# A change to a kernel

A Trainium2 kernel in raw Bass. Each change is traced through the code before it is run; then its result is given, and at the end why.

## The inputs

From the reference program:

~~~python
kernel_name = 'mk_seq_preln_d1_jaxref_r4_a8d051'
~~~

The reference program's inputs, by name, type and shape:

~~~text
L0_attn_x: float32 [4, 2048, 256]
L0_attn_ln_g: float32 [256]
L0_attn_ln_b: float32 [256]
L0_attn_h1_w1: float32 [256, 1024]
L0_attn_h1_b1: float32 [1024]
L0_attn_h1_w2: float32 [1024, 256]
L0_attn_h1_b2: float32 [256]
L0_attn_h2_w1: float32 [256, 1024]
L0_attn_h2_b1: float32 [1024]
L0_attn_h2_w2: float32 [1024, 256]
L0_attn_h2_b2: float32 [256]
L0_attn_fm_w1: float32 [256, 1024]
L0_attn_fm_b1: float32 [1024]
L0_attn_fm_w2: float32 [1024, 256]
L0_attn_fm_b2: float32 [256]
L0_ffn_routing_W: float32 [8, 256]
L0_ffn_expert_bias: float32 [8]
L0_ffn_sW1: float32 [256, 128]
L0_ffn_sb1: float32 [128]
L0_ffn_sW2: float32 [128, 256]
L0_ffn_sb2: float32 [256]
L0_ffn_rW1: float32 [8, 256, 128]
L0_ffn_rb1: float32 [8, 128]
L0_ffn_rW2: float32 [8, 128, 256]
L0_ffn_rb2: float32 [8, 256]
~~~

## The kernel

This version passes the check below. Parts that the changes do not touch are left out, as marked.

~~~python
from contextlib import ExitStack
import concourse.bass as bass
from concourse import mybir
F32 = mybir.dt.float32
F32R = mybir.dt.float32r
U32 = mybir.dt.uint32
ALU = mybir.AluOpType
ACT = mybir.ActivationFunctionType
P = 128
TOKENS_PER_BLOCK = 512
TILES = TOKENS_PER_BLOCK // P
CHUNK_TILES = 2
CHUNKS = TILES // CHUNK_TILES
EPS = 1e-5
def bass_preln_layer(nc, x, ln_g, ln_b, h1_w1, h1_b1, h1_w2, h1_b2, h2_w1, h2_b1, h2_w2, h2_b2,
                     fm_w1, fm_b1, fm_w2, fm_b2, routing_W, expert_bias, sW1, sb1, sW2, sb2,
                     rW1, rb1, rW2, rb2, out):
    batches, seq, D = x.shape
    DI = h1_w1.shape[1]
    NBLK = batches * seq // TOKENS_PER_BLOCK
    BLOCKS_PER_BATCH = seq // TOKENS_PER_BLOCK
    KD = D // P
    NH = DI // P
    EXPERTS = routing_W.shape[0]
    UNITS = EXPERTS + 1
# ... lines 26 to 29 left out
    x2_dram = nc.dram_tensor("x2_between_phases", (P, NBLK * TILES, D), F32, kind="Internal").ap()
    KB = 1024
    base = ((nc.sbuf_base + 31) // 32) * 32
    class Region:
        def __init__(self, at):
            self.at = at
        def put(self, name, shape, dt=F32):
            t = nc.alloc_sbuf_tensor_at(name, shape, dt, offset=self.at)
            n = 4
            for s in shape[1:]:
                n *= s
            self.at += (n + 31) // 32 * 32
            assert self.at <= nc.sbuf_usable_end, (name, self.at)
            return t
    with ExitStack() as ctx:
        def sem(name):
            return ctx.enter_context(nc.semaphore(name))
# ... lines 47 to 49 left out
        C_HALF, C_QUARTER, C_INVN, C_EPS, C_NEGHALF = (consts[:, j, :] for j in range(5))
# ... lines 51 to 53 left out
        ROW = dict(h2_b1=0, h1_b1=NH, fm_b1=2 * NH, h2_b2=3 * NH, h1_b2=3 * NH + KD, rb1=3 * NH + 2 * KD)
        ROW["sb1"] = ROW["rb1"] + EXPERTS
        ROW["routing"] = ROW["sb1"] + 1
        NROWS = ROW["routing"] + KD * EXPERTS
        cols = common.put("cols", [P, NROWS])
        def col(name, k=0):
            return cols[:, ROW[name] + k:ROW[name] + k + 1]
        phase_base = common.at
        r1 = Region(phase_base)
        W = {}
# ... lines 64 to 71 left out
        QT = [qreg.put(f"QT_{p_}", [P, KD, T4], F32R) for p_ in ("hi", "lo")]
        ntok = [r1.put(f"ntok_{p_}", [P, TILES, D], F32R) for p_ in ("hi", "lo")]
        KT = [r1.put(f"KT_{p_}", [P, KD, T4], F32R) for p_ in ("hi", "lo")]
# ... lines 75 to 86 left out
        G = [r1.put(f"G_{p_}", [P, 3, T4], F32R) for p_ in ("hi", "lo")]
# ... lines 88 to 90 left out
        SP_ = [r1.put(f"S_{p_}", [P, CHUNKS, 384], F32R) for p_ in ("hi", "lo")]
# ... lines 92 to 125 left out
        H = [r3.put(f"H_{p_}", [P, 3, T4], F32R) for p_ in ("hi", "lo")]
# ... lines 127 to 150 left out
        XT = [XT0, XT1]
        cfT = [cfT0, cfT1]
        bank = [ctx.enter_context(nc.psum_tensor(f"bank{j}", [P, 512], F32)) for j in range(8)]
        upB, A, B, M = bank[0:2], bank[2:4], bank[4:6], bank[6:8]
        up3, CB, Y, M1 = bank[0:3], bank[3:5], bank[5:7], bank[7]
        def tok2(b):
            return b[:, :].rearrange("p (t d) -> p t d", t=2)
# ... lines 158 to 169 left out
        def mm(o, lhsT, rhs, start=False, stop=False):
            return nc.tensor.matmul(o, lhsT, rhs, start=start, stop=stop, skip_group_check=True)
        def mm3(o, w, v, ws, vs, start=False, stop=False):
            mm(o, w[1][ws], v[0][vs], start=start)
            mm(o, w[0][ws], v[1][vs])
            return mm(o, w[0][ws], v[0][vs], stop=stop)
        HU = 2 * NH
        FU = 3 * NH
        def unit_base(i):
            return 0 if isinstance(i, int) and i == 0 else i * FU - NH
        def off(i):
            return 0 if isinstance(i, int) and i == 0 else 1
        MLP = ("h2", "h1", "fm")
        B1 = ("h2_b1", "h1_b1", "fm_b1")
        LAG = 3
        routing_cols = cols[:, ROW["routing"]:NROWS].rearrange("p (k e) -> p k e", k=KD)
        W2 = {(mlp, w): (W[mlp, w, "hi"], W[mlp, w, "lo"]) for mlp in MLP for w in (1, 2)}
        def zero_or_state(i):
            if isinstance(i, int):
                return 0 if i % BLOCKS_PER_BATCH == 0 else 1
            return (((i % BLOCKS_PER_BATCH) + 3) >> 2).with_bounds(min_val=0, max_val=1)
        def one(i):
            return bass.ds(i, 1) if not isinstance(i, int) else slice(i, i + 1)
        def par(i):
            return one(i % 2)
        BIAS_LO = 32
        ROUTE = 18
        LAST = UNITS - LAG
        def at_parity(q, even, odd):
            return m[odd] if q else m[even]
        def routing_bank(b, j):
            return A[j] if is_first(b) else M1
        def x2_of(b):
            slot = b % 4
            return x2[:, one(slot if isinstance(b, int) else slot.with_bounds(min_val=0, max_val=3)), :, :]\
                .rearrange("p o t d -> p (o t) d")
        def pairs(eng, body):
            body(0, 0, 2)
            with eng.Fori(0, NBLK // 2 - 2) as j:
                body(2 * j + 1, 1, 2)
                body(2 * j + 2, 0, 2)
            for b in range(NBLK - 3, NBLK):
                body(b, b % 2, min(2, NBLK - 1 - b))
        def is_first(b):
            return isinstance(b, int) and b == 0
        def half_count(b, q):
            return (b - q) // 2 + 1 if isinstance(b, int) else ((b - q) >> 1) + 1
        with nc.Block() as block:
            @block.sync
            def _(sp):
                def load(b, q):
                    sp.dma_start(x2_of(b), x2_dram[:, bass.ds(b * TILES, TILES), :])\
                      .then_inc(at_parity(q, "m_ldx_even", "m_ldx_odd"), 16)
                def store(b, q):
                    sp.wait_ge(m["m_yout"], 2 * (b + 1))
                    sp.wait_ge(m["m_whi"], 1)
                    sp.dma_start(out_tok[:, bass.ds(b * TILES, TILES), :], y[q][:, :, :])\
                      .then_inc(at_parity(q, "m_out_even", "m_out_odd"), 16)
                def store_then_load(b, q):
                    store(b, q)
                    load(b + 3, 1 - q)
# ... lines 231 to 245 left out
                def load_x(i):
                    sp.wait_ge(s["x_used"], i)
                    sp.wait_ge(s["x_used"], 1)
                    sp.dma_start(xin[:, :, :], x_tok[:, bass.ds(i * TILES, TILES), :]).then_inc(s["ld_x"], 16)
                def store_x2(i):
                    sp.wait_ge(s["x2_ready"], 2 * (i + 1) + 2)
                    sp.wait_ge(s["x2_ready"], 1)
                    sp.dma_start(x2_dram[:, bass.ds(i * TILES, TILES), :],
                                 resid[:, par(i), :, :].rearrange("p o t d -> p (o t) d")).then_inc(s["fb2_st_x2"], 16)
                load_x(1)
                with sp.Fori(1, NBLK - 1) as i:
                    load_x(i + 1)
                    store_x2(i - 1)
                sp.wait_ge(s["down_done"], unit_base(NBLK - 1) + HU)
                for k in range(KD):
                    sp.dma_start(e1_32[:, k, 0:EXPERTS, :], rW1[:, k * P:(k + 1) * P, :].rearrange("e p h -> p e h"))\
# ... lines 262 to 290 left out
            def _(pool):
# ... lines 292 to 304 left out
                def rstd(st, w, stat_sem, stat_count, done, done_before):
# ... lines 306 to 312 left out
                    for o, a, b, op in ((w[0], w[2], C_HALF, ALU.mult), (w[5], w[3], w[3], ALU.mult),
# ... lines 314 to 318 left out
                        k += 1
                def x2_rstd(b):
                    rstd(stats2, lnw2, m["m_stats"], TILES * (b + 1), m["m_rstd"], 10 * b)
                def act_pow(b):
                    pool.wait_ge(m["m_r"], ROUTE * b + 13)
                    g.tensor_tensor(rt[:, 8, :, :], rt[:, 6, :, :], half8[:, :, :], ALU.pow).then_inc(m["m_act"], 1)
                gB3 = gB[:, :].unsqueeze(1).to_broadcast([P, TILES, D])
                bB3 = bB[:, :].unsqueeze(1).to_broadcast([P, TILES, D])
                def norm_n(i):
                    rstd(stats, lnw, s["a_stats"], 8 * i + 4, s["a_rstd"], 20 * i)
                    rstd(stats, lnw, s["a_stats"], 8 * i + 8, s["a_rstd"], 20 * i + 10)
                    if isinstance(i, int) and i == 0:
                        return
                    pool.wait_ge(s["a_norm"], 2 * TILES * (i + 1))
                    g.tensor_tensor(n32[:, :, :], n32[:, :, :], gB3, ALU.mult).then_inc(s["a_out"], 1)
                    pool.wait_ge(s["a_out"], 2 * i + 1)
                    g.tensor_tensor(n32[:, :, :], n32[:, :, :], bB3, ALU.add).then_inc(s["a_out"], 1)
                def norm_t(i):
                    rstd(stats, lnw, s["e_stats"], 8 * i + 4, s["e_rstd"], 20 * i)
                    rstd(stats, lnw, s["e_stats"], 8 * i + 8, s["e_rstd"], 20 * i + 10)
                    if isinstance(i, int) and i == NBLK - 1:
                        return
                    pool.wait_ge(s["e_norm"], 2 * TILES * (i + 1))
                    g.tensor_tensor(work[:, :, :], work[:, :, :], gB3, ALU.mult).then_inc(s["e_out"], 1)
                    pool.wait_ge(s["e_out"], 2 * i + 1)
                    g.tensor_tensor(work[:, :, :], work[:, :, :], bB3, ALU.add).then_inc(s["e_out"], 1)
# ... lines 345 to 348 left out
                with pool.Fori(1, NBLK - 1) as i:
                    norm_n(i + 1)
                    norm_t(i)
                pool.wait_ge(s["down_done"], unit_base(NBLK - 1) + HU)
                g.memset(bias32[:, :], 0.0).then_inc(m["m_pool"], 1)
                g.memset(sel[:, :, :].bitcast(F32), 0.0).then_inc(m["m_pool"], 1)
# ... lines 355 to 357 left out
                for half in range(2):
                    pool.wait_ge(m["m_pool"], 3 + EXPERTS + half)
                    g.affine_select(out=sel[:, :, :], in_=sel[:, :, :].bitcast(F32), compare_op=ALU.not_equal,
                                    fill=1.0, base=-EXPERTS * half, pattern=[[-1, EXPERTS], [0, P]],
                                    channel_multiplier=1).then_inc(m["m_pool"], 1)
                pool.wait_ge(s["delta_ready"], 2 * NBLK)
                g.memset(cfx[:, :, :], 0.0).then_inc(m["m_pool"], 1)
                pool.wait_ge(m["m_pool"], 14)
                for r in (0, BIAS_LO):
                    g.memset(cfx[:, :, r + 2 * EXPERTS:r + 2 * EXPERTS + 1], 1.0).then_inc(m["m_pool"], 1)
                norm_t(NBLK - 1)
                x2_rstd(0)
                act_pow(0)
                x2_rstd(1)
                def turn(b, q, ahead):
                    if ahead >= 1:
                        act_pow(b + 1)
                    if ahead >= 2:
                        x2_rstd(b + 2)
                pairs(pool, turn)
            @block.scalar
            def _(act):
                a = nc.scalar
                def hi_weights(key):
                    act.wait_ge(s[f"ld_{key[0]}w{key[1]}"], 16)
                    if key == ("fm", 1):
                        act.wait_ge(s["w_lo"], 4)
                    a.copy(W[key[0], key[1], "hi"][:, :, :], stage[key][:, :, :]).then_inc(s["w_hi"], 1)
                def unit(i, u, j, ht, slot_off, between=None):
                    U = unit_base(i) + u
                    slot = (slot_off + u) % 3
                    known_first = isinstance(i, int) and i == 0
                    act.wait_ge(s["up_ready"], U + 1)
                    if not (known_first and u < 3):
# ... lines 392 to 400 left out
                def hi_T(dst, banks, ps, hi, before):
                    for k in range(KD):
                        act.wait_ge(s[ps], before + k + 1)
                        a.copy(dst[0][:, k, :], banks[k][:, :]).then_inc(s[hi], 1)
                def nT_hi(i):
                    hi_T(nT, A, "nT_ps", "nT_hi", 2 * i)
                    a.copy(ntok[0][:, :, :], n32[:, :, :]).then_inc(s["ntok_hi"], 1)
                def state_hi(c, i):
                    if c == 0:
                        if not (isinstance(i, int) and i == 0):
                            act.wait_ge(s["state_add"], 2 * i)
                            act.wait_ge(s["qs_done"], 2 * i - 1)
                        src = state[:, one(zero_or_state(i)), :]
                    else:
                        act.wait_ge(s["state_add"], 2 * i + 1)
                        if not (isinstance(i, int) and i == 0):
                            act.wait_ge(s["qs_done"], 2 * i)
                        src = state[:, 1:2, :]
                    a.copy(St[c][0][:, :], src.rearrange("p o n -> p (o n)")).then_inc(s["state_hi"], 1)
                def next_units(i):
                    for u in range(LAG):
                        unit(i, u, 0, u, off(i))
                def h_part(i):
                    first = isinstance(i, int) and i == 0
                    for u in range(LAG, HU):
                        unit(i, u, u // NH, u % NH, off(i))
                        if u == 9 and not first:
                            hi_T(n2T, M, "n2T_ps", "n2T_hi", 2 * (i - 1))
                        if first and u in (8, 9):
                            hi_weights(("fm", u - 7))
                        if u == 10:
                            for f in range(KD):
                                if f == 0:
                                    act.wait_ge(s["k_ready"], i + 1)
                                else:
                                    act.wait_ge(s["down_done"], unit_base(i) + NH)
                                a.activation(KT32[:, f, :], A[f][:, :], ACT.Identity,
                                             bias=col("h2_b2", f)).then_inc(s["k_f32"], 1)
                                a.activation(KT[0][:, f, :], A[f][:, :], ACT.Identity,
                                             bias=col("h2_b2", f)).then_inc(s["k_hi"], 1)
                        if u == 13:
                            if first:
                                act.wait_ge(s["w_lo"], 6)
                            for h in range(2):
                                act.wait_ge(s["ktok_ps"], 2 * i + h + 1)
                                a.copy(Ktok[0][:, 2 * h:2 * h + 2, :], tok2(M[h])).then_inc(s["ktok_hi"], 1)
                def fm_units(i, lo_, hi_, base):
                    for v_ in range(lo_, hi_):
                        q_first = (lambda: QT_hi(i, 0)) if base == HU and v_ == LAG - 1 else None
                        unit(i, base + v_, 2, v_, 1, q_first)
                def QT_hi(i, f):
                    if f == 0:
                        act.wait_ge(s["q_ready"], i + 1)
                    else:
                        act.wait_ge(s["down_done"], unit_base(i) + HU)
                    a.activation(QT[0][:, f, :], B[f][:, :], ACT.Identity,
                                 bias=col("h1_b2", f)).then_inc(s["q_hi"], 1)
                def attention(i, last):
                    if isinstance(i, int) and i == 0:
                        QT_hi(i, 0)
                    QT_hi(i, 1)
# ... lines 462 to 470 left out
                    if not last:
                        nT_hi(i + 1)
                def XT_hi(b, q, k):
                    act.wait_ge(m["m_T_ps"], 2 * b + k + 1)
                    a.copy(XT[q][0][:, k, :], routing_bank(b, k)[:, :]).then_inc(m["m_T_hi"], 1)
                def softplus_tables(b):
                    a.preload_act_table_set("natural_log_exp_and_others")
                    act.wait_ge(m["m_r"], ROUTE * b + 4)
                    a.activation(rt[:, 3, :, :], rt[:, 2, :, :], ACT.Exp, scale=-1.0).then_inc(m["m_exp"], 1)
                    act.wait_ge(m["m_r"], ROUTE * b + 5)
                    a.activation(rt[:, 5, :, :], rt[:, 4, :, :], ACT.Ln).then_inc(m["m_ln"], 1)
                def cfT_out(b, q):
                    act.wait_ge(m["m_cfT_ps"], b + 1)
                    a.copy(cfT[q][:, :], routing_bank(b, 1)[:, :]).then_inc(m["m_cfT"], 1)
# ... lines 485 to 512 left out
                act.wait_ge(m["m_out_odd"], 16)
                act.wait_ge(m["m_out_even"], 16)
                a.copy(eW1[0][:, :, :, :], e1_32[:, :, :, :]).then_inc(m["m_whi"], 1)
                a.copy(eW2[0][:, :, :], e2_32[:, :, :]).then_inc(m["m_whi"], 1)
                a.copy(biasR[:, :], bias32[:, :]).then_inc(m["m_whi"], 1)
                hi_T(n2T, M, "n2T_ps", "n2T_hi", 2 * last)
                fm_units(NBLK, 0, 2, 0)
                for k in range(KD):
                    XT_hi(0, 0, k)
                fm_units(NBLK, 2, 4, 0)
                softplus_tables(0)
                fm_units(NBLK, 4, NH, 0)
                def turn(b, q, ahead):
                    first = is_first(b)
                    late = 2 * int(first)
                    cfT_out(b, q)
                    for u in range(UNITS):
                        U = UNITS * b + u
                        slot, two = u % 3, (q + u) % 2
                        bias = col("rb1", u) if u < EXPERTS else col("sb1")
                        act.wait_ge(m["m_up"], U + 1)
                        if not (first and u < 2):
                            act.wait_ge(m["m_split"], U - 1)
                        a.activation(s32[:, two, :], up3[slot][:, :], ACT.Silu, bias=bias).then_inc(m["m_silu"], 1)
                        if not (first and u < 3):
                            act.wait_ge(m["m_down"], U - 2)
                        if u < EXPERTS:
                            act.wait_ge(m["m_mult"], EXPERTS * b + u + 1)
                            a.copy(H[0][:, slot, :], h32[:, two, :]).then_inc(m["m_hhi"], 1)
                        else:
                            a.activation(H[0][:, slot, :], up3[slot][:, :], ACT.Silu, bias=bias)\
                             .then_inc(m["m_hhi"], 1)
                        if ahead >= 1:
                            if u - late in (0, 1):
                                XT_hi(b + 1, 1 - q, u - late)
                            if u - late == 2:
                                softplus_tables(b + 1)
                pairs(act, turn)
            @block.vector
            def _(dve):
                v = nc.vector
                def lo(dst, src, hi):
                    return v.tensor_tensor(dst, src, hi.bitcast(F32), ALU.subtract)
                def lo_weights(key, before):
                    dve.wait_ge(s["w_hi"], before + 1)
                    lo(W[key[0], key[1], "lo"][:, :, :], stage[key][:, :, :],
                       W[key[0], key[1], "hi"][:, :, :]).then_inc(s["w_lo"], 1)
                def lo_T(dst, banks, hi, lo_, before):
                    for k in range(KD):
                        dve.wait_ge(s[hi], before + k + 1)
                        lo(dst[1][:, k, :], banks[k][:, :], dst[0][:, k, :]).then_inc(s[lo_], 1)
                def nT_lo(i):
                    lo_T(nT, A, "nT_hi", "nT_lo", 2 * i)
                    dve.wait_ge(s["ntok_hi"], i + 1)
                    lo(ntok[1][:, :, :], n32[:, :, :], ntok[0][:, :, :]).then_inc(s["ntok_lo"], 1)
                def row_stats(buf, done):
                    for t in range(TILES):
                        v.bn_stats(stats[:, t, :], buf[:, t, :]).then_inc(done, 1)
                def normalise(dst, src, done):
                    for t in range(TILES):
                        v.tensor_scalar(dst[:, t, :], src[:, t, :], lnw[:, 0, t:t + 1], lnw[:, 1, t:t + 1],
                                        ALU.subtract, ALU.mult).then_inc(done, 1)
                def scale_shift(buf, at_sem, at_count, norm_sem, norm_count, done, done_before):
                    dve.wait_ge(at_sem, at_count)
                    dve.wait_ge(norm_sem, norm_count)
                    v.tensor_tensor(buf[:, :, :], buf[:, :, :], gB[:, :].unsqueeze(1).to_broadcast([P, TILES, D]),
                                    ALU.mult).then_inc(done, 1)
                    dve.wait_ge(done, done_before + 1)
                    v.tensor_tensor(buf[:, :, :], buf[:, :, :], bB[:, :].unsqueeze(1).to_broadcast([P, TILES, D]),
                                    ALU.add).then_inc(done, 1)
                def xa_of(i):
                    return xa[:, par(i), :, :].rearrange("p o t d -> p (o t) d")
                def resid_of(i):
                    return resid[:, par(i), :, :].rearrange("p o t d -> p (o t) d")
                def a_step(i, step):
                    if step == 0:
                        dve.wait_ge(s["ld_x"], 16 * (i + 1))
                        row_stats(xin, s["a_stats"])
                    elif step == 1:
                        dve.wait_ge(s["a_rstd"], 20 * i + 10)
                        normalise(xa_of(i), xin, s["a_norm"])
                    elif step == 2:
                        dve.wait_ge(s["a_norm"], 2 * TILES * i + TILES)
                        v.tensor_copy(touch1[:, :], lnw[:, 0, :])
                        row_stats(xa_of(i), s["a_stats"])
                    else:
                        dve.wait_ge(s["a_rstd"], 20 * i + 20)
                        normalise(n32, xa_of(i), s["a_norm"])
                def residual(i):
                    dve.wait_ge(s["fb2_st_x2"], 16 if isinstance(i, int) and i == 0 else 16 * i)
                    v.tensor_tensor(resid_of(i), xin[:, :, :], xa_of(i), ALU.add).then_inc(s["x_used"], 1)
                    dve.wait_ge(s["x_used"], i + 1)
                    v.tensor_tensor(resid_of(i), resid_of(i), fb2B[:, :].unsqueeze(1).to_broadcast([P, TILES, D]),
                                    ALU.add).then_inc(s["resid_set"], 1)
                def unit(i, u, slot_off):
                    U = unit_base(i) + u
                    slot = (slot_off + u) % 3
                    dve.wait_ge(s["gelu_done"], U + 1)
                    lo(G[1][:, slot, :], G32[:, u % 2, :], G[0][:, slot, :]).then_inc(s["split_ready"], 1)
                def e_step(i, step):
                    w3 = work[:, :, :]
                    if step == 0:
                        dve.wait_ge(s["t_gelu"], 2 * i + 2)
                        row_stats(work, s["e_stats"])
                    elif step == 1:
                        dve.wait_ge(s["e_rstd"], 20 * i + 10)
                        normalise(work, work, s["e_norm"])
                    elif step == 2:
                        dve.wait_ge(s["e_norm"], 2 * TILES * i + TILES)
                        v.tensor_tensor(w3, w3, gB[:, :].unsqueeze(1).to_broadcast([P, TILES, D]),
# ... lines 623 to 635 left out
                def state_lo(c, i):
                    dve.wait_ge(s["state_hi"], 2 * i + c + 1)
                    src = state[:, one(zero_or_state(i)), :] if c == 0 else state[:, 1:2, :]
                    lo(St[c][1][:, :], src.rearrange("p o n -> p (o n)"), St[c][0][:, :]).then_inc(s["state_lo"], 1)
                def add_delta(c, i):
                    dve.wait_ge(s["delta_ready"], 2 * i + c + 1)
                    src = state[:, one(zero_or_state(i)), :] if c == 0 else state[:, 1:2, :]
                    dve.wait_ge(s["state_lo"], 2 * i + c + 1)
                    v.tensor_tensor(state[:, 1, :], M[c][:, :], src.rearrange("p o n -> p (o n)"),
                                    ALU.add).then_inc(s["state_add"], 1)
                def next_units(i):
                    for u in range(LAG):
                        unit(i, u, off(i))
# ... lines 649 to 671 left out
                def QT_lo(i, f):
                    dve.wait_ge(s["q_hi"], 2 * i + f + 1)
                    v.scalar_tensor_tensor(out=QT[1][:, f, :], in0=B[f][:, :], scalar=col("h1_b2", f),
                                           in1=QT[0][:, f, :].bitcast(F32), op0=ALU.add,
                                           op1=ALU.subtract).then_inc(s["q_lo"], 1)
                def attention(i, last):
# ... lines 678 to 694 left out
                    if not last:
                        state_lo(0, i + 1)
                        nT_lo(i + 1)
                def x2_out(i, units):
                    r = resid_of(i)
                    dve.wait_ge(s["resid_set"], i + 1)
                    for h in range(2):
                        if h == 0:
                            dve.wait_ge(s["f_ready"], i + 1)
                        else:
                            dve.wait_ge(s["down_done"], units)
                        v.tensor_tensor(r[:, 2 * h:2 * h + 2, :], tok2(B[h]), r[:, 2 * h:2 * h + 2, :],
                                        ALU.add).then_inc(s["x2_ready"], 1)
                def fm_units(i, lo_, hi_, base, e_block=None):
                    for v_ in range(lo_, hi_):
                        if base == HU and v_ == LAG - 1:
                            QT_lo(i, 0)
                        unit(i, base + v_, 1)
                        if e_block is not None and v_ > LAG:
                            e_step(e_block, v_ - LAG - 1)
                def x2_stats(b, q):
                    dve.wait_ge(at_parity(q, "m_ldx_even", "m_ldx_odd"), 16 * half_count(b, q))
                    v.tensor_copy(touch[:, 0:4], ident[:, 0:4])
                    for t in range(TILES):
                        v.bn_stats(stats2[:, t, :], x2_of(b)[:, t, :]).then_inc(m["m_stats"], 1)
                def x2_normalise(b):
                    dve.wait_ge(m["m_rstd"], 10 * (b + 1))
                    if not is_first(b):
                        dve.wait_ge(m["m_T_ps"], 2 * b)
                    for t in range(TILES):
                        v.tensor_scalar(xn[:, t, :], x2_of(b)[:, t, :], lnw2[:, 0, t:t + 1], lnw2[:, 1, t:t + 1],
                                        ALU.subtract, ALU.mult).then_inc(m["m_norm"], 1)
                def XT_lo(b, q, k):
                    dve.wait_ge(m["m_T_hi"], 2 * b + k + 1)
                    lo(XT[q][1][:, k, :], routing_bank(b, k)[:, :], XT[q][0][:, k, :]).then_inc(m["m_T_lo"], 1)
                def r_step(b, k):
                    dve.wait_ge(m["m_r"], ROUTE * b + k)
                R = [rt[:, j, :, :] for j in range(11)]
                def softplus_start(b):
                    lg = routing_bank(b, 0)[:, 0:TILES * 2 * EXPERTS].rearrange("p (t e) -> p t e", t=TILES)
                    r = m["m_r"]
                    dve.wait_ge(m["m_lg_ps"], b + 1)
                    v.tensor_tensor(R[0], lg[:, :, EXPERTS:2 * EXPERTS],
                                    ebB[:, :].unsqueeze(1).to_broadcast([P, TILES, EXPERTS]), ALU.add).then_inc(r, 1)
                    r_step(b, 1)
                    v.tensor_tensor(R[1], lg[:, :, 0:EXPERTS], R[0], ALU.add).then_inc(r, 1)
                    r_step(b, 2)
                    v.tensor_scalar(R[0], R[1], -1.0, None, ALU.mult).then_inc(r, 1)
                    r_step(b, 3)
                    v.tensor_tensor(R[2], R[1], R[0], ALU.max).then_inc(r, 1)
                    dve.wait_ge(m["m_exp"], b + 1)
                    v.tensor_scalar(R[4], R[3], 1.0, None, ALU.add).then_inc(r, 1)
                def softplus_end(b):
                    r = m["m_r"]
                    r_step(b, 5)
                    v.tensor_scalar(R[0], R[4], -1.0, None, ALU.add).then_inc(r, 1)
                    r_step(b, 6)
                    v.tensor_scalar(R[7], R[0], 1e-30, None, ALU.max).then_inc(r, 1)
                    r_step(b, 7)
                    v.reciprocal(R[9], R[7]).then_inc(r, 1)
                    v.scalar_tensor_tensor(out=R[0], in0=R[0], scalar=0.0, in1=R[3], op0=ALU.is_equal,
                                           op1=ALU.mult).then_inc(r, 1)
                    r_step(b, 9)
                    v.tensor_tensor(R[9], R[9], R[3], ALU.mult).then_inc(r, 1)
                    v.scalar_tensor_tensor(out=R[0], in0=R[1], scalar=0.0, in1=R[0], op0=ALU.max,
                                           op1=ALU.add).then_inc(r, 1)
                    r_step(b, 11)
                    dve.wait_ge(m["m_ln"], b + 1)
                    v.tensor_tensor(R[6], R[5], R[9], ALU.mult).then_inc(r, 1)
                    r_step(b, 12)
                    v.tensor_tensor(R[6], R[6], R[0], ALU.add).then_inc(r, 1)
                def select(b):
                    r = m["m_r"]
                    v.tensor_copy(touch[:, 0:4], R[1][:, :, 0])
                    for t in range(TILES):
                        mx = v.max(top8[:, t, :], R[1][:, t, :])
                    mx.then_inc(r, 1)
                    r_step(b, 14)
                    v.tensor_copy(touch[:, 4:8], top8[:, :, 0])
                    for t in range(TILES):
                        mx = v.max_index(topi[:, t, :], top8[:, t, :], R[1][:, t, :])
                    mx.then_inc(r, 1)
                    r_step(b, 15)
                    v.tensor_copy(topf[:, :, 0:2], topi[:, :, 0:2]).then_inc(r, 1)
                    r_step(b, 16)
                    io = iota[:, :].unsqueeze(1).to_broadcast([P, TILES, EXPERTS])
                    v.tensor_tensor(R[10], io, topf[:, :, 0:1].to_broadcast([P, TILES, EXPERTS]), ALU.is_equal)
                    v.tensor_tensor(R[2], io, topf[:, :, 1:2].to_broadcast([P, TILES, EXPERTS]),
                                    ALU.is_equal).then_inc(r, 1)
                    r_step(b, 17)
                    v.tensor_tensor(R[10], R[10], R[2], ALU.add).then_inc(r, 1)
                def combine(b):
                    dve.wait_ge(m["m_act"], b + 1)
                    r_step(b, ROUTE)
                    v.tensor_tensor(R[7], R[10], R[8], ALU.mult).then_inc(m["m_cf"], 1)
                    dve.wait_ge(m["m_cf"], 2 * b + 1)
                    if not is_first(b):
                        dve.wait_ge(m["m_cfT_ps"], b)
                    v.tensor_copy(cfh[:, :, :], R[7]).then_inc(m["m_cf"], 1)
                    dve.wait_ge(m["m_cf"], 2 * b + 2)
                    for r in (0, BIAS_LO):
                        v.tensor_copy(cfx[:, :, r:r + EXPERTS], cfh[:, :, :].bitcast(F32))
                        last = lo(cfx[:, :, r + EXPERTS:r + 2 * EXPERTS], R[7], cfh[:, :, :])
                    last.then_inc(m["m_cfx"], 1)
                def output(b, q):
                    if not is_first(b):
                        dve.wait_ge(at_parity(q, "m_out_even", "m_out_odd"), 16 * half_count(b, q))
                    for h in range(2):
                        dve.wait_ge(m["m_y"], 2 * b + h + 1)
                        v.tensor_tensor(y[q][:, 2 * h:2 * h + 2, :], tok2(Y[h]), x2_of(b)[:, 2 * h:2 * h + 2, :],
                                        ALU.add).then_inc(m["m_yout"], 1)
# ... lines 806 to 826 left out
                with dve.Fori(1, NBLK - 1) as i:
# ... lines 828 to 831 left out
                    next_units(i + 1)
                    x2_out(i - 1, unit_base(i + 1))
                last = NBLK - 1
                h_part(last, True)
                fm_units(last, 0, LAG, HU)
                attention(last, True)
                for v_ in range(LAG, NH):
                    unit(last, HU + v_, 1)
                    for step in ((0,), (1,), (2, 3), (4,), (5,))[v_ - LAG]:
                        e_step(last, step)
                    if v_ == LAG + 3:
                        x2_stats(0, 0)
                scale_shift(work, s["ld_const"], 16 * 2, s["e_norm"], 2 * TILES * NBLK, s["e_out"], 2 * last)
                lo_T(n2T, M, "n2T_hi", "n2T_lo", 2 * last)
                x2_out(last - 1, unit_base(NBLK))
                x2_normalise(0)
                dve.wait_ge(m["m_whi"], 1)
                lo(rw[:, :, EXPERTS:2 * EXPERTS], routing_cols, rw[:, :, 0:EXPERTS]).then_inc(m["m_wlo"], 1)
                fm_units(NBLK, 0, 2, 0)
                for k in range(KD):
                    XT_lo(0, 0, k)
                fm_units(NBLK, 2, 3, 0)
                softplus_start(0)
                dve.wait_ge(m["m_whi"], 4)
                lo(eW1[1][:, :, :, :].rearrange("p k e h -> p (k e h)"), e1_32[:, :, :, :].rearrange("p k e h -> p (k e h)"),
                   eW1[0][:, :, :, :].rearrange("p k e h -> p (k e h)")).then_inc(m["m_wlo"], 1)
                fm_units(NBLK, 3, 4, 0)
                softplus_end(0)
                select(0)
                fm_units(NBLK, 4, 5, 0)
                lo(eW2[1][:, :, :], e2_32[:, :, :], eW2[0][:, :, :]).then_inc(m["m_wlo"], 1)
                low = slice(BIAS_LO, 2 * BIAS_LO)
                lo(biasR[low, :], bias32[low, :], biasR[low, :]).then_inc(m["m_wlo"], 1)
                fm_units(NBLK, 5, 6, 0)
                x2_stats(1, 1)
                fm_units(NBLK, 6, 7, 0)
                dve.wait_ge(m["m_pool"], 16)
                combine(0)
                fm_units(NBLK, 7, NH, 0)
                x2_normalise(1)
                def turn(b, q, ahead):
                    late = 2 * int(is_first(b))
                    if is_first(b):
                        x2_out(NBLK - 1, unit_base(NBLK) + NH)
                    for u in range(UNITS):
                        U = UNITS * b + u
                        slot, two = u % 3, (q + u) % 2
                        if u < EXPERTS:
                            dve.wait_ge(m["m_silu"], U + 1)
                            dve.wait_ge(m["m_cfb"], EXPERTS * b + u + 1)
                            v.tensor_tensor(h32[:, two, :], CB[u % 2][:, :], s32[:, two, :],
                                            ALU.mult).then_inc(m["m_mult"], 1)
                        if not is_first(b) and u == LAG - 1:
                            output(b - 1, 1 - q)
                        if ahead >= 1 and u == 6 + late // 2:
                            combine(b + 1)
                        dve.wait_ge(m["m_hhi"], U + 1)
                        lo(H[1][:, slot, :], (h32 if u < EXPERTS else s32)[:, two, :],
                           H[0][:, slot, :]).then_inc(m["m_split"], 1)
                        if ahead >= 1:
                            if u - late in (0, 1):
                                XT_lo(b + 1, 1 - q, u - late)
                            if u - late == 2:
                                softplus_start(b + 1)
                            if u - late == 3:
                                softplus_end(b + 1)
                            if u - late == 4:
                                select(b + 1)
                        if ahead >= 2:
                            if u == 5:
                                x2_stats(b + 2, q)
                            if u == 7:
                                x2_normalise(b + 2)
                pairs(dve, turn)
                output(NBLK - 1, 1)
            @block.tensor
            def _(pe):
                t_ = nc.tensor
                def up(i, u, j, ht, src):
                    U = unit_base(i) + u
                    first = isinstance(i, int) and i == 0
                    if not (first and u < 2):
                        pe.wait_ge(s["gelu_done"], U - 1)
                    b = upB[u % 2]
                    w = W2[MLP[j], 1]
                    for k in range(KD):
                        last = mm3(b[:, :], w, src, (slice(None), k, slice(ht * P, ht * P + P)),
                                   (slice(None), k, slice(None)), start=(k == 0), stop=(k == KD - 1))
                    last.then_inc(s["up_ready"], 1)
                def down_rows(i, u, ht, slot_off):
                    pe.wait_ge(s["split_ready"], unit_base(i) + u + 1)
                    slot = (slot_off + u) % 3
                    for t in range(TILES):
                        last = mm3(tok2(B[t // 2])[:, t % 2, :], G, W2["fm", 2],
                                   (slice(None), slot, slice(t * P, t * P + P)), (slice(None), ht, slice(None)),
                                   start=(ht == 0 and t % 2 == 0), stop=(ht == NH - 1))
                        if ht == NH - 1 and t % 2 == 1 and t < TILES - 1:
                            last.then_inc(s["f_ready"], 1)
                    return last
                def transposes(src_tile, banks, ps):
                    for k in range(KD):
                        for t in range(TILES):
                            last = t_.transpose(banks[k][:, t * P:(t + 1) * P], src_tile[:, t, k * P:(k + 1) * P],
                                                ident[:, :])
                        last.then_inc(s[ps], 1)
                def T_nT(i):
                    pe.wait_ge(s["a_out"], 2 * i + 2)
                    if not (isinstance(i, int) and i == 0):
                        pe.wait_ge(s["s_masked"], 4 * i)
                    transposes(n32, A, "nT_ps")
                def T_n2T(i):
                    pe.wait_ge(s["e_out"], 2 * i + 2)
                    transposes(work, M, "n2T_ps")
                def down_h(i, u, o):
                    j = u // NH
                    ht = u % NH
                    acc, ready = ((A, "k_ready"), (B, "q_ready"))[j]
                    if ht == 0 and not (isinstance(i, int) and i == 0):
                        if j == 0:
                            pe.wait_ge(s["t_gelu"], 2 * i)
                        else:
                            pe.wait_ge(s["x2_ready"], 2 * i)
                    pe.wait_ge(s["split_ready"], unit_base(i) + u + 1)
                    slot = (o + u) % 3
                    w = W2[MLP[j], 2]
# ... lines 957 to 963 left out
                def down(i, u):
                    if u < HU:
                        down_h(i, u, off(i))
                        return
                    if u == HU:
                        pe.wait_ge(s["q_lo"], 2 * i + 2)
                    down_rows(i, u, u - HU, 1).then_inc(s["down_done"], 1)
                def next_units(i, has_fm):
                    pe.wait_ge(s["nT_lo"], 2 * (i + 1))
                    for u in range(LAG):
                        up(i, u, 0, u, nT)
                        if has_fm:
                            down(i - 1, FU - LAG + u)
                def h_part(i):
                    first = isinstance(i, int) and i == 0
                    for u in range(LAG, HU):
                        if first and u in (3, 8, 11):
                            pe.wait_ge(s["w_lo"], {3: 2, 8: 3, 11: 4}[u])
                        up(i, u, u // NH, u % NH, nT)
                        down(i, u - LAG)
                        if u == 9 and not first:
                            T_n2T(i - 1)
                        if u == 13:
                            pe.wait_ge(s["k_f32"], 2 * i + 2)
                            if not first:
                                pe.wait_ge(s["n2T_lo"], 2 * i)
                            for h in range(2):
# ... lines 991 to 1032 left out
                        T_nT(i + 1)
                def fm_units(i, lo_, hi_):
                    if lo_ == 0:
                        pe.wait_ge(s["n2T_lo"], 2 * i)
                    for v_ in range(lo_, hi_):
                        up(i, HU + v_, 2, v_, n2T)
                        down(i, HU + v_ - LAG)
                def T_X(b, k):
                    if k == 0:
                        pe.wait_ge(m["m_norm"], TILES * (b + 1))
                        if is_first(b):
                            pe.wait_ge(s["s_masked"], 4 * NBLK)
                        else:
                            pe.wait_ge(m["m_cfT"], b)
                    elif not is_first(b):
                        pe.wait_ge(m["m_T_lo"], 2 * b + 1)
                    for t in range(TILES):
                        last = nc.tensor.transpose(routing_bank(b, k)[:, t * P:(t + 1) * P], xn[:, t, k * P:(k + 1) * P],
                                                   ident[:, :])
                    last.then_inc(m["m_T_ps"], 1)
                def logits(b, q):
                    pe.wait_ge(m["m_T_lo"], 2 * (b + 1))
                    E2 = 2 * EXPERTS
                    for t in range(TILES):
                        for k in range(KD):
                            for part in (1, 0):
                                last = mm(routing_bank(b, 0)[:, t * E2:(t + 1) * E2], XT[q][part][:, k, t * P:(t + 1) * P],
                                          rw[:, k, :], start=(t == 0 and k == 0 and part == 1),
                                          stop=(k == KD - 1 and part == 0))
                    last.then_inc(m["m_lg_ps"], 1)
                def T_cf(b):
                    pe.wait_ge(m["m_cfx"], b + 1)
                    for t in range(TILES):
                        last = nc.tensor.transpose(routing_bank(b, 1)[:, t * P:(t + 1) * P], cfx[:, t, :], ident[:, :])
                    last.then_inc(m["m_cfT_ps"], 1)
                def expert_up(b, q, u):
                    U = UNITS * b + u
                    if not (is_first(b) and u < 3):
                        pe.wait_ge(m["m_hhi"], U - 2)
                    elif u < 2:
                        pe.wait_ge(s["gelu_done"], unit_base(NBLK) + NH - 1 + u)
                    for k in range(KD):
                        last = mm3(up3[u % 3][:, :], eW1, XT[q], (slice(None), k, u, slice(None)),
                                   (slice(None), k, slice(None)), start=(k == 0), stop=(k == KD - 1))
                    last.then_inc(m["m_up"], 1)
                def spread(b, q, u):
                    if u == 0:
                        pe.wait_ge(m["m_cfT"], b + 1)
                    if not (is_first(b) and u < 2):
                        pe.wait_ge(m["m_mult"], EXPERTS * b + u - 1)
                    elif u == 1:
                        pe.wait_ge(s["x2_ready"], 2 * NBLK + 1)
                    mm(CB[u % 2][:, :], sel[:, u, :], cfT[q][:, :], start=True, stop=True).then_inc(m["m_cfb"], 1)
                def expert_down(b, u):
                    pe.wait_ge(m["m_split"], UNITS * b + u + 1)
                    for t in range(TILES):
                        if u == 0 and t % 2 == 0 and not is_first(b):
                            pe.wait_ge(m["m_yout"], 2 * b - 1 + t // 2)
                        elif u == 0 and t == 0:
                            pe.wait_ge(m["m_wlo"], 4)
                            pe.wait_ge(s["x2_ready"], 2 * NBLK + 2)
                        last = mm3(tok2(Y[t // 2])[:, t % 2, :], H, eW2, (slice(None), u % 3, slice(t * P, t * P + P)),
                                   (slice(None), u, slice(None)), start=(u == 0 and t % 2 == 0))
                    last.then_inc(m["m_down"], 1)
                def biases(b, q):
                    rows = slice(0, 2 * BIAS_LO)
                    for t in range(TILES):
                        last = mm(tok2(Y[t // 2])[:, t % 2, :], cfT[q][rows, t * P:(t + 1) * P], biasR[rows, :],
                                  stop=True)
                        if t % 2 == 1:
                            last.then_inc(m["m_y"], 1)
# ... lines 1104 to 1130 left out
                for v_ in range(NH + LAG):
                    if v_ < NH:
                        up(NBLK, v_, 2, v_, n2T)
                    else:
                        if v_ == NH:
                            pe.wait_ge(m["m_wlo"], 2)
                        expert_up(0, 0, v_ - NH)
                    if v_ >= LAG:
                        if v_ == LAG:
                            pe.wait_ge(s["x2_ready"], 2 * NBLK)
                        down_rows(NBLK, v_ - LAG, v_ - LAG, 1).then_inc(s["down_done"], 1)
                    if v_ == 1:
                        T_X(0, 0)
                        T_X(0, 1)
                    if v_ == 2:
                        pe.wait_ge(m["m_wlo"], 1)
                        logits(0, 0)
                    if v_ == NH + 1:
                        T_cf(0)
                spread(0, 0, 0)
                def turn(b, q, ahead):
                    first = is_first(b)
                    late = 2 * int(first)
                    for u in range(UNITS):
                        lead_in = first and u < LAG
                        if not lead_in:
                            expert_up(b, q, u)
                        if u == 0 and not first:
                            expert_down(b - 1, LAST)
                            spread(b, q, 0)
                        elif u > 0:
                            if u < EXPERTS:
                                spread(b, q, u)
                            if u >= LAG:
                                expert_down(b, u - LAG)
                            elif not first:
                                expert_down(b - 1, LAST + u)
                                if u == LAG - 1:
                                    biases(b - 1, 1 - q)
                        if ahead >= 1:
                            if u - late in (0, 1):
                                T_X(b + 1, u - late)
                            if u - late == 2:
                                logits(b + 1, 1 - q)
                            if u == UNITS - 1:
                                T_cf(b + 1)
                pairs(pe, turn)
                for u in range(LAST, UNITS):
                    expert_down(NBLK - 1, u)
                biases(NBLK - 1, 1)
_INS = ["L0_attn_x", "L0_attn_ln_g", "L0_attn_ln_b", "L0_attn_h1_w1", "L0_attn_h1_b1", "L0_attn_h1_w2",
        "L0_attn_h1_b2", "L0_attn_h2_w1", "L0_attn_h2_b1", "L0_attn_h2_w2", "L0_attn_h2_b2", "L0_attn_fm_w1",
        "L0_attn_fm_b1", "L0_attn_fm_w2", "L0_attn_fm_b2", "L0_ffn_routing_W", "L0_ffn_expert_bias",
        "L0_ffn_sW1", "L0_ffn_sb1", "L0_ffn_sW2", "L0_ffn_sb2", "L0_ffn_rW1", "L0_ffn_rb1", "L0_ffn_rW2",
        "L0_ffn_rb2"]
_OUTS = [((4, 2048, 256), "float32")]
def kernel(**inputs):
# ... lines 1188 to 1193 left out
    for name in _INS:
        a = _np.ascontiguousarray(inputs[name])
        arrays[f"in_{name}_dram"] = a
        args.append(nc.dram_tensor(f"in_{name}_dram", a.shape, _mybir.dt.from_np(a.dtype), kind="ExternalInput").ap())
    for i, (shape, dtype) in enumerate(_OUTS):
        dt = _mybir.dt.from_np(_np.dtype(dtype))
        args.append(nc.dram_tensor(f"out_{i}_dram", shape, dt, kind="ExternalOutput").ap())
# ... lines 1201 to 1204 left out
~~~

## The check

Each version is built for the chip and then run in the instruction-level simulator with its race detector on. The run must end, and the outputs must be finite and agree with the reference within bounds. A version can fail by a data race, a semaphore race, a deadlock, NaN or inf, wrong values, a read of memory that it has not written, or a refusal by the build. The simulator fills memory that was never written with NaN and refuses most reads of bytes that still belong to an earlier tile. The race detector takes semaphore waits and drains, with what follows from them, as order. Queue order serves between TensorE's matmuls and transposes, except in the row-tile case below; on another engine it does not order a compute instruction's write after an earlier compute instruction's read, whatever the distance. It also counts as data races, when nothing orders them, two engines on one PSUM bank and 32-partition quadrant, reads included; two matmuls from different row tiles of one tiling mode into one bank and quadrant; and two Pool instructions in which different Q7 cores both read or both write the same 16 partitions, the cores being counted from each operand's start partition. A wait on an engine's compute instruction covers its earlier compute instructions. Most reads of SBUF or PSUM bytes last written under another tensor's name are refused, padding included.

## Change 1, to the kernel above

~~~diff
--- before.py
+++ after.py
@@ -522,9 +522,10 @@
                 fm_units(NBLK, 2, 4, 0)
                 softplus_tables(0)
                 fm_units(NBLK, 4, NH, 0)
+                XT_hi(1, 1, 0)
                 def turn(b, q, ahead):
                     first = is_first(b)
-                    late = 2 * int(first)
+                    late = int(first)
                     cfT_out(b, q)
                     for u in range(UNITS):
                         U = UNITS * b + u
@@ -543,8 +544,8 @@
                             a.activation(H[0][:, slot, :], up3[slot][:, :], ACT.Silu, bias=bias)\
                              .then_inc(m["m_hhi"], 1)
                         if ahead >= 1:
-                            if u - late in (0, 1):
-                                XT_hi(b + 1, 1 - q, u - late)
+                            if u in (0, 1) and not (first and u == 1):
+                                XT_hi(b + 1, 1 - q, u + late)
                             if u - late == 2:
                                 softplus_tables(b + 1)
                 pairs(act, turn)
@@ -843,10 +844,10 @@
                         x2_stats(0, 0)
                 scale_shift(work, s["ld_const"], 16 * 2, s["e_norm"], 2 * TILES * NBLK, s["e_out"], 2 * last)
                 lo_T(n2T, M, "n2T_hi", "n2T_lo", 2 * last)
-                x2_out(last - 1, unit_base(NBLK))
-                x2_normalise(0)
                 dve.wait_ge(m["m_whi"], 1)
                 lo(rw[:, :, EXPERTS:2 * EXPERTS], routing_cols, rw[:, :, 0:EXPERTS]).then_inc(m["m_wlo"], 1)
+                x2_normalise(0)
+                x2_out(last - 1, unit_base(NBLK))
                 fm_units(NBLK, 0, 2, 0)
                 for k in range(KD):
                     XT_lo(0, 0, k)
@@ -858,19 +859,20 @@
                 fm_units(NBLK, 3, 4, 0)
                 softplus_end(0)
                 select(0)
+                x2_stats(1, 1)
                 fm_units(NBLK, 4, 5, 0)
                 lo(eW2[1][:, :, :], e2_32[:, :, :], eW2[0][:, :, :]).then_inc(m["m_wlo"], 1)
                 low = slice(BIAS_LO, 2 * BIAS_LO)
                 lo(biasR[low, :], bias32[low, :], biasR[low, :]).then_inc(m["m_wlo"], 1)
                 fm_units(NBLK, 5, 6, 0)
-                x2_stats(1, 1)
+                x2_normalise(1)
                 fm_units(NBLK, 6, 7, 0)
                 dve.wait_ge(m["m_pool"], 16)
                 combine(0)
                 fm_units(NBLK, 7, NH, 0)
-                x2_normalise(1)
+                XT_lo(1, 1, 0)
                 def turn(b, q, ahead):
-                    late = 2 * int(is_first(b))
+                    late = int(is_first(b))
                     if is_first(b):
                         x2_out(NBLK - 1, unit_base(NBLK) + NH)
                     for u in range(UNITS):
@@ -883,14 +885,14 @@
                                             ALU.mult).then_inc(m["m_mult"], 1)
                         if not is_first(b) and u == LAG - 1:
                             output(b - 1, 1 - q)
-                        if ahead >= 1 and u == 6 + late // 2:
+                        if ahead >= 1 and u == 6 + late:
                             combine(b + 1)
                         dve.wait_ge(m["m_hhi"], U + 1)
                         lo(H[1][:, slot, :], (h32 if u < EXPERTS else s32)[:, two, :],
                            H[0][:, slot, :]).then_inc(m["m_split"], 1)
                         if ahead >= 1:
-                            if u - late in (0, 1):
-                                XT_lo(b + 1, 1 - q, u - late)
+                            if u in (0, 1) and not (is_first(b) and u == 1):
+                                XT_lo(b + 1, 1 - q, u + late)
                             if u - late == 2:
                                 softplus_start(b + 1)
                             if u - late == 3:
@@ -1147,10 +1149,11 @@
                         logits(0, 0)
                     if v_ == NH + 1:
                         T_cf(0)
+                        T_X(1, 0)
                 spread(0, 0, 0)
                 def turn(b, q, ahead):
                     first = is_first(b)
-                    late = 2 * int(first)
+                    late = int(first)
                     for u in range(UNITS):
                         lead_in = first and u < LAG
                         if not lead_in:
@@ -1168,8 +1171,8 @@
                                 if u == LAG - 1:
                                     biases(b - 1, 1 - q)
                         if ahead >= 1:
-                            if u - late in (0, 1):
-                                T_X(b + 1, u - late)
+                            if u in ((1,) if first else (0, 1)):
+                                T_X(b + 1, u)
                             if u - late == 2:
                                 logits(b + 1, 1 - q)
                             if u == UNITS - 1:
~~~

### Trace

1. The diff, hunk by hunk.
 - ACT: adds `XT_hi(1, 1, 0)` before `pairs(act, turn)`; `late` becomes 1 in block 0. It touches `XT[1][0]`, bank 7 (`M1`), `m_T_ps` and `m_T_hi`.
 - ACT turn: `XT_hi` now at u in (0, 1), and in block 0 only at u=0, with k=1.
 - DVE tail: the `rw` low part and `x2_normalise(0)` now precede `x2_out(last - 1, ...)`. Touches `rw`, `xn`, `resid`, banks 4 and 5, `m_wlo`, `m_norm`, `x2_ready`.
 - DVE lead-in: `x2_stats(1, 1)` and `x2_normalise(1)` move earlier, and `XT_lo(1, 1, 0)` is added before the turns. Touches `stats2`, `lnw2`, `xn`, `m_stats`, `m_norm`, `m_T_lo`.
 - DVE turn: `combine` at `6 + late`; `XT_lo` is re-indexed like `XT_hi`.
 - PE: adds `T_X(1, 0)` after `T_cf(0)` at `v_ == NH + 1`; `late` becomes 1.
 - PE turn: `T_X(b + 1, u)` at u=1 only in block 0, else at u in (0, 1).

2. Constants. Tokens are 4*2048, so NBLK = 8192/512 = 16 and KD = 256/128 = 2. The tuple of steps indexed by `v_ - LAG` has five entries, so NH = 8. Pool counts `3 + EXPERTS + half` and then 14, so EXPERTS = 8 and UNITS = 9. `bank[5:7]` is Y, and `M1` is bank 7.

3. Do the re-indexed counts still add up? In block 0 the transposes of block 1 are k=0 (lead-in) and k=1 (u=1). ACT copies k=0 in the lead-in and k=1 at u=0, where `u + late` = 1. DVE does the same. In block 1 and later, `late` is 0 and k = u on all three engines. So `m_T_ps`, `m_T_hi` and `m_T_lo` each advance by 2 a block, and the numbering is consistent.

4. One ordering inside turn 0 needs a look: ACT asks for k=1 at u=0, after `m_hhi` of unit 0. PE issues `T_X(1, 1)` at u=1, following `spread(0, 0, 1)`. That spread has `first and u < 2`, so it waits only on `x2_ready` 2*16+1 = 33, which DVE supplies at the start of its turn 0. `T_X(1, 1)` itself needs `m_T_lo` >= 3. Nothing there needs ACT's unit 1, so the placement does not by itself form a cycle.

5. The moved DVE blocks. `x2_normalise(0)` still waits for `m_rstd` 10, and its inputs come from `x2_stats(0, 0)` at `v_ == LAG + 3`. `x2_stats(1, 1)` rewrites `stats2` after DVE has seen `m_rstd` 10, so Pool's first use has ended. Pool rewrites `lnw2` in `x2_rstd(1)` only after `m_stats` 8, which comes from DVE after `x2_normalise(0)`.

6. `x2_normalise(1)` waits for `m_rstd` 20 and `m_T_ps` 2. Pool's path to 20 runs through `act_pow(0)`, which needs `m_r` 13. `softplus_end(0)` issues the thirteenth increment before both moved blocks. The wait `m_T_ps` 2 covers both reads of `xn` by `T_X(0, *)`. The moved block is therefore reachable and ordered as far as the printed lines go. What shares bytes with `xn` is in lines left out.

7. Delayed `x2_out(last - 1)`: it now follows `m_whi` >= 1. The line in which ACT raises that to 1 is left out. Whether anything before it needs the delayed `x2_ready` cannot be settled from the print.

8. The new `T_X(1, 0)` on PE. Its waits are:
 `pe.wait_ge(m["m_norm"], TILES * (b + 1))`, that is 8, and then
 `if is_first(b): ... else: pe.wait_ge(m["m_cfT"], b)`.
 With b = 1, `is_first(1)` is false, so the second wait is `m_cfT` >= 1. The body of `T_X` is not in the diff.

9. Who raises `m_cfT`? The printed increment is in `cfT_out`: `a.copy(cfT[q][:, :], routing_bank(b, 1)[:, :]).then_inc(m["m_cfT"], 1)`. Its use is the first line of ACT's `turn`, so the first increment comes from `turn(0, 0, 2)`, inside `pairs(act, turn)`. It waits on `m_cfT_ps` 1, which `T_cf(0)` gives just before the new transpose on PE, so that half is available.

10. Can ACT get to `turn(0)`? The line before it is now `XT_hi(1, 1, 0)`. It runs `act.wait_ge(m["m_T_ps"], 2 * b + k + 1)` with b=1, k=0, that is 3. `m_T_ps` is raised by `T_X` alone in the print: `T_X(0, 0)` gives 1 and `T_X(0, 1)` gives 2. The third increment is `T_X(1, 0)`.

11. Closing the loop: PE sits before `T_X(1, 0)` with `m_cfT` = 0 and needs 1. ACT sits before its `turn(0)` with `m_T_ps` = 2 and needs 3. The increment each one lacks lies behind the other's wait. Each engine has one instruction stream, as the Trainium skill's architecture page states, and the halted stream cannot reach its later instruction. In the old code ACT's first `XT_hi(1, ...)` came at u=2 of turn 0, after `cfT_out(0, 0)`, so the cycle did not exist.

12. Could another line raise `m_cfT` early? ACT's lines 485 to 512 are left out. But `spread(0, 0, 0)` relies on `m_cfT` >= 1 to mean that `cfT[0]` has been written, and `T_X(b)` on b meaning block b-1 was copied out. An extra early increment would break both counts in the passing version.

13. Do the engines reach that point? `T_cf(0)` needs `m_cfx` 1, which DVE gives in `combine(0)` before units 7 and the stop at `XT_lo(1, 1, 0)`. ACT needs `up_ready` for the eighth fm unit, and `up(NBLK, 7, ...)` is at `v_` = 7 on PE, before `v_` = 9. DVE then stops at `m_T_hi` 3, which ACT never raises. All three streams halt, and SP waits for `m_yout`.

14. Weighing: the cycle between PE and ACT is certain on every schedule and does not depend on timing. A race through the earlier `xn` write, or a stall through step 7, is only possible and rests on unseen lines; the latter would be the same kind of failure. The forecast is that the run stops for ever in the lead-in to the second phase, PE on `m_cfT` and ACT on `m_T_ps`.

Verdict before the run: it deadlocks (chance of passing: 2 in 100).

### Result

The version deadlocked.

~~~text
DeadlockException: Deadlock detected!
simulate(): machine quiescent with 60 timeline(s) still parked — deadlock:
  core 0 I-1482: parked on SemWait { wait: SyncWait { sync_type: semaphore, id: 176, ant_name: Some("m_T_ps"), wait_mode: sem_ge_imm, wait_value: Some(3), wait_reg: None }, receive_overhead_ns: 8 }
  core 0 I-232: parked on SemWait { wait: SyncWait { sync_type: semaphore, id: 161, ant_name: Some("x2_ready"), wait_mode: sem_ge_imm, wait_value: Some(34), wait_reg: None }, receive_overhead_ns: 0 }
  core 0 I-2715: parked on SemWait { wait: SyncWait { sync_type: semaphore, id: 177, ant_name: Some("m_T_hi"), wait_mode: sem_ge_imm, wait_value: Some(3), wait_reg: None }, receive_overhead_ns: 7 }
[cut]
~~~

## Trying a fix

Step 11 found it: `m_T_ps` 3 is ACT in the added `XT_hi(1, 1, 0)`, `m_T_hi` 3 is DVE in `XT_lo(1, 1, 0)`, and `x2_ready` 34 is likely SP behind DVE. PE's `m_cfT` line is cut. ACT must run `cfT_out(0, 0)` first.

~~~diff
--- before.py
+++ after.py
@@ -523,9 +523,11 @@
                 softplus_tables(0)
                 fm_units(NBLK, 4, NH, 0)
+                cfT_out(0, 0)
                 XT_hi(1, 1, 0)
                 def turn(b, q, ahead):
                     first = is_first(b)
                     late = int(first)
-                    cfT_out(b, q)
+                    if not first:
+                        cfT_out(b, q)
                     for u in range(UNITS):
                         U = UNITS * b + u
~~~

`T_cf(0)` precedes `T_X(1, 0)` on PE, so ACT can raise `m_cfT` to 1 and PE can then raise `m_T_ps` to 3. Skipping the copy in turn 0 keeps one increment per block. The later waits, `m_T_lo` 3 and `m_T_ps` 4, are reachable. The remaining risk is the placement of `XT1`: its earlier write might meet bytes that `down_rows` for unit 7 still reads. The allocation is not printed, so a race remains possible. Chance of passing: 77 in 100.

The patched version passed the check.

The run confirms that the cycle is gone and that the earlier `XT[1]` write the forecast feared causes no race in the simulator; the patched version was not run on a chip. The patch cures the fault and keeps every hoisted call. It does not gain one further overlap: `T_X(1, 0)` still waits for block 0's `cfT_out`, though that copy reads `A[1]`, not `M1`. Skipping this wait for block 1 in `T_X` is another place to mend. SP is named by elimination: the printed lines hold ACT, DVE, PE and Pool at other waits, and the SP call itself is in left-out lines.

## Why change 1 failed

A wait may stand ahead of other work in a stream only if its increment does not depend on that work. The code's waits show this, and so does the Trainium skill: engines have separate instruction streams, and unsatisfiable semaphore waits hang. Before the change, PE's `T_X(1, 0)` and ACT's matching copy both came at u=2 of turn 0, and ACT had already passed `cfT_out(0, q)`. A chip would hang too (not run).

The trace in hindsight. The forecast before the first run was right; steps 8 to 11 decided it. Step 13 has one false phrase, "SP waits for `m_yout`": the messages show a wait for `x2_ready` 34, which by elimination is SP's. It fits `store_x2(15)`, 2*(15+1)+2 = 34, though that call is not printed. Recounted and sound: thirteen `m_r` increments, NH = 8, EXPERTS = 8. Step 12 and the doubts in steps 6 and 7 rested on left-out lines. The patched version keeps `x2_out(last - 1, ...)` after `m_whi` and `x2_normalise(1)` early, so the simulator meets no stall or race there.

To carry over. When work for the next block is hoisted ahead of the turns on two engines, evaluate every wait inside the hoisted helper at the new block number. Check that its increment does not depend, directly or through another engine, on work that stands behind that wait.
